# Rescheduling the interaction tower: split-low work two units earlier, partial sums after the unit's matmuls, MLP pieces placed around the quad transposes, and ScalarE sums spread over several units

A Trainium2 kernel in raw Bass, reviewed for correctness before it was run.

## The reference

~~~python
import numpy as np
import jax
import jax.numpy as jnp
def _softmax(x, axis=-1):
    return jax.nn.softmax(x, axis=axis)
def _gelu(x):
    return jax.nn.gelu(x, approximate=True)
def _silu(x):
    return jax.nn.silu(x)
def _sigmoid(x):
    return jax.nn.sigmoid(x)
def _layernorm(x, axis=-1, eps=1e-05):
    m = jnp.mean(x, axis=axis, keepdims=True)
    v = jnp.var(x, axis=axis, keepdims=True)
    return (x - m) / jnp.sqrt(v + eps)
def _scatter_add(tgt, idx, src, axis=0):
    return tgt.at[idx].add(src)
def _segment_sum(src, seg, n):
    return jax.ops.segment_sum(src, seg, n)
kernel_name = 'mk_dlrm_tower_d1_rec_r8_437481'
def setup_inputs(seed: int=0):
    np.random.seed(seed)
    _w = jnp.asarray
    def _rec_inputs():
        import jax
        import jax.numpy as jnp
        _tk = jax.random.key(seed)
        dense_ctx = jax.random.normal(jax.random.fold_in(_tk, 190), (512, 16), jnp.float32)
        ids = jnp.stack([jax.random.randint(jax.random.fold_in(_tk, 200 + f), (512,), 0, v, jnp.int32) for f, v in enumerate([125000, 12500, 12500, 12500, 1000, 1250, 1250, 1000, 1250, 12500, 1000, 1000, 1000, 125000, 12500, 125000, 1000, 1250, 1000, 12500, 1000, 1000, 1250, 1000, 1250, 1250, 12500, 1250, 1000, 1250, 12500, 1000])], axis=1)
        tbl_0 = 0.05 * jax.random.normal(jax.random.fold_in(_tk, 500 + 0), (125000, 64), jnp.float32)
        tbl_1 = 0.05 * jax.random.normal(jax.random.fold_in(_tk, 500 + 1), (12500, 64), jnp.float32)
        tbl_2 = 0.05 * jax.random.normal(jax.random.fold_in(_tk, 500 + 2), (12500, 64), jnp.float32)
        tbl_3 = 0.05 * jax.random.normal(jax.random.fold_in(_tk, 500 + 3), (12500, 64), jnp.float32)
        tbl_4 = 0.05 * jax.random.normal(jax.random.fold_in(_tk, 500 + 4), (1000, 64), jnp.float32)
        tbl_5 = 0.05 * jax.random.normal(jax.random.fold_in(_tk, 500 + 5), (1250, 64), jnp.float32)
        tbl_6 = 0.05 * jax.random.normal(jax.random.fold_in(_tk, 500 + 6), (1250, 64), jnp.float32)
        tbl_7 = 0.05 * jax.random.normal(jax.random.fold_in(_tk, 500 + 7), (1000, 64), jnp.float32)
        tbl_8 = 0.05 * jax.random.normal(jax.random.fold_in(_tk, 500 + 8), (1250, 64), jnp.float32)
        tbl_9 = 0.05 * jax.random.normal(jax.random.fold_in(_tk, 500 + 9), (12500, 64), jnp.float32)
        tbl_10 = 0.05 * jax.random.normal(jax.random.fold_in(_tk, 500 + 10), (1000, 64), jnp.float32)
        tbl_11 = 0.05 * jax.random.normal(jax.random.fold_in(_tk, 500 + 11), (1000, 64), jnp.float32)
        tbl_12 = 0.05 * jax.random.normal(jax.random.fold_in(_tk, 500 + 12), (1000, 64), jnp.float32)
        tbl_13 = 0.05 * jax.random.normal(jax.random.fold_in(_tk, 500 + 13), (125000, 64), jnp.float32)
        tbl_14 = 0.05 * jax.random.normal(jax.random.fold_in(_tk, 500 + 14), (12500, 64), jnp.float32)
        tbl_15 = 0.05 * jax.random.normal(jax.random.fold_in(_tk, 500 + 15), (125000, 64), jnp.float32)
        tbl_16 = 0.05 * jax.random.normal(jax.random.fold_in(_tk, 500 + 16), (1000, 64), jnp.float32)
        tbl_17 = 0.05 * jax.random.normal(jax.random.fold_in(_tk, 500 + 17), (1250, 64), jnp.float32)
        tbl_18 = 0.05 * jax.random.normal(jax.random.fold_in(_tk, 500 + 18), (1000, 64), jnp.float32)
        tbl_19 = 0.05 * jax.random.normal(jax.random.fold_in(_tk, 500 + 19), (12500, 64), jnp.float32)
        tbl_20 = 0.05 * jax.random.normal(jax.random.fold_in(_tk, 500 + 20), (1000, 64), jnp.float32)
        tbl_21 = 0.05 * jax.random.normal(jax.random.fold_in(_tk, 500 + 21), (1000, 64), jnp.float32)
        tbl_22 = 0.05 * jax.random.normal(jax.random.fold_in(_tk, 500 + 22), (1250, 64), jnp.float32)
        tbl_23 = 0.05 * jax.random.normal(jax.random.fold_in(_tk, 500 + 23), (1000, 64), jnp.float32)
        tbl_24 = 0.05 * jax.random.normal(jax.random.fold_in(_tk, 500 + 24), (1250, 64), jnp.float32)
        tbl_25 = 0.05 * jax.random.normal(jax.random.fold_in(_tk, 500 + 25), (1250, 64), jnp.float32)
        tbl_26 = 0.05 * jax.random.normal(jax.random.fold_in(_tk, 500 + 26), (12500, 64), jnp.float32)
        tbl_27 = 0.05 * jax.random.normal(jax.random.fold_in(_tk, 500 + 27), (1250, 64), jnp.float32)
        tbl_28 = 0.05 * jax.random.normal(jax.random.fold_in(_tk, 500 + 28), (1000, 64), jnp.float32)
        tbl_29 = 0.05 * jax.random.normal(jax.random.fold_in(_tk, 500 + 29), (1250, 64), jnp.float32)
        tbl_30 = 0.05 * jax.random.normal(jax.random.fold_in(_tk, 500 + 30), (12500, 64), jnp.float32)
        tbl_31 = 0.05 * jax.random.normal(jax.random.fold_in(_tk, 500 + 31), (1000, 64), jnp.float32)
        _rk = jax.random.fold_in(_tk, 7)
        W_top1 = 0.0441942 * jax.random.normal(jax.random.fold_in(_tk, 801), (512, 512), jnp.float32)
        W_top2 = 0.0441942 * jax.random.normal(jax.random.fold_in(_tk, 802), (512, 256), jnp.float32)
        W_top3 = 0.0625 * jax.random.normal(jax.random.fold_in(_tk, 803), (256, 1), jnp.float32)
        b_top1 = jnp.zeros((512,), jnp.float32)
        b_top2 = jnp.zeros((256,), jnp.float32)
        return (dense_ctx, ids, tbl_0, tbl_1, tbl_2, tbl_3, tbl_4, tbl_5, tbl_6, tbl_7, tbl_8, tbl_9, tbl_10, tbl_11, tbl_12, tbl_13, tbl_14, tbl_15, tbl_16, tbl_17, tbl_18, tbl_19, tbl_20, tbl_21, tbl_22, tbl_23, tbl_24, tbl_25, tbl_26, tbl_27, tbl_28, tbl_29, tbl_30, tbl_31, W_top1, b_top1, W_top2, b_top2, W_top3)
    dense_ctx, ids, tbl_0, tbl_1, tbl_2, tbl_3, tbl_4, tbl_5, tbl_6, tbl_7, tbl_8, tbl_9, tbl_10, tbl_11, tbl_12, tbl_13, tbl_14, tbl_15, tbl_16, tbl_17, tbl_18, tbl_19, tbl_20, tbl_21, tbl_22, tbl_23, tbl_24, tbl_25, tbl_26, tbl_27, tbl_28, tbl_29, tbl_30, tbl_31, W_top1, b_top1, W_top2, b_top2, W_top3 = _rec_inputs()
    def _L0_rec_setup():
        import jax, jax.numpy as jnp
        import numpy as np
        FIELDS = 32
        EMBED = 64
        PAIRS = FIELDS * (FIELDS - 1) // 2
        BATCH = 256
        key = jax.random.key(seed)
        k1, k2 = jax.random.split(key)
        x = jax.random.normal(k1, (BATCH, FIELDS, EMBED), dtype=jnp.float32)
        kernel = jax.random.normal(k2, (EMBED, PAIRS, EMBED), dtype=jnp.float32) * 0.05
        return {'x': x, 'kernel': kernel}
    _L0_rec_all = _L0_rec_setup()
    _L0_rec_in = {k: v for k, v in _L0_rec_all.items() if k in ('kernel',)}
    del _L0_rec_all
    return {'dense_ctx': dense_ctx, 'ids': ids, 'tbl_0': tbl_0, 'tbl_1': tbl_1, 'tbl_2': tbl_2, 'tbl_3': tbl_3, 'tbl_4': tbl_4, 'tbl_5': tbl_5, 'tbl_6': tbl_6, 'tbl_7': tbl_7, 'tbl_8': tbl_8, 'tbl_9': tbl_9, 'tbl_10': tbl_10, 'tbl_11': tbl_11, 'tbl_12': tbl_12, 'tbl_13': tbl_13, 'tbl_14': tbl_14, 'tbl_15': tbl_15, 'tbl_16': tbl_16, 'tbl_17': tbl_17, 'tbl_18': tbl_18, 'tbl_19': tbl_19, 'tbl_20': tbl_20, 'tbl_21': tbl_21, 'tbl_22': tbl_22, 'tbl_23': tbl_23, 'tbl_24': tbl_24, 'tbl_25': tbl_25, 'tbl_26': tbl_26, 'tbl_27': tbl_27, 'tbl_28': tbl_28, 'tbl_29': tbl_29, 'tbl_30': tbl_30, 'tbl_31': tbl_31, 'W_top1': W_top1, 'b_top1': b_top1, 'W_top2': W_top2, 'b_top2': b_top2, 'W_top3': W_top3, 'L0_rec_kernel': _L0_rec_in['kernel']}
def reference(dense_ctx, ids, tbl_0, tbl_1, tbl_2, tbl_3, tbl_4, tbl_5, tbl_6, tbl_7, tbl_8, tbl_9, tbl_10, tbl_11, tbl_12, tbl_13, tbl_14, tbl_15, tbl_16, tbl_17, tbl_18, tbl_19, tbl_20, tbl_21, tbl_22, tbl_23, tbl_24, tbl_25, tbl_26, tbl_27, tbl_28, tbl_29, tbl_30, tbl_31, W_top1, b_top1, W_top2, b_top2, W_top3, L0_rec_kernel):
    import jax
    import jax.numpy as jnp
    def _L0_rec_ref(x, kernel):
        import jax, jax.numpy as jnp
        import numpy as np
        FIELDS = 32
        EMBED = 64
        PAIRS = FIELDS * (FIELDS - 1) // 2
        BATCH = 256
        iu, ju = jnp.triu_indices(FIELDS, k=1)
        p = x[:, iu, :]
        q = x[:, ju, :]
        result = jnp.einsum('bpe,fpe,bpf->bp', p, kernel, q)
        return result
    e = jnp.stack([tbl_0[ids[:, 0]], tbl_1[ids[:, 1]], tbl_2[ids[:, 2]], tbl_3[ids[:, 3]], tbl_4[ids[:, 4]], tbl_5[ids[:, 5]], tbl_6[ids[:, 6]], tbl_7[ids[:, 7]], tbl_8[ids[:, 8]], tbl_9[ids[:, 9]], tbl_10[ids[:, 10]], tbl_11[ids[:, 11]], tbl_12[ids[:, 12]], tbl_13[ids[:, 13]], tbl_14[ids[:, 14]], tbl_15[ids[:, 15]], tbl_16[ids[:, 16]], tbl_17[ids[:, 17]], tbl_18[ids[:, 18]], tbl_19[ids[:, 19]], tbl_20[ids[:, 20]], tbl_21[ids[:, 21]], tbl_22[ids[:, 22]], tbl_23[ids[:, 23]], tbl_24[ids[:, 24]], tbl_25[ids[:, 25]], tbl_26[ids[:, 26]], tbl_27[ids[:, 27]], tbl_28[ids[:, 28]], tbl_29[ids[:, 29]], tbl_30[ids[:, 30]], tbl_31[ids[:, 31]]], axis=1)
    z = _L0_rec_ref(e, L0_rec_kernel)
    z = z.reshape(z.shape[0], -1)
    h = jnp.concatenate([z, dense_ctx], axis=1)
    h = jnp.maximum(h @ W_top1 + b_top1, 0.0)
    h = jnp.maximum(h @ W_top2 + b_top2, 0.0)
    y = h @ W_top3
    return y
_drawn_inputs = setup_inputs
def setup_inputs(seed=0):
    import zlib
    import numpy as np
    out = dict(_drawn_inputs(seed))
    spreads = {'b_top1': (0.0, 0.1), 'b_top2': (0.0, 0.1)}
    factors = {'tbl_0': 6.658,
     'tbl_1': 6.055,
     'tbl_2': 5.746,
     'tbl_3': 5.832,
     'tbl_4': 4.95,
     'tbl_5': 6.513,
     'tbl_6': 5.69,
     'tbl_7': 5.001,
     'tbl_8': 5.216,
     'tbl_9': 5.757,
     'tbl_10': 5.578,
     'tbl_11': 5.78,
     'tbl_12': 5.437,
     'tbl_13': 5.076,
     'tbl_14': 6.158,
     'tbl_15': 5.742,
     'tbl_16': 5.375,
     'tbl_17': 5.756,
     'tbl_18': 4.929,
     'tbl_19': 5.691,
     'tbl_20': 5.404,
     'tbl_21': 5.953,
     'tbl_22': 5.928,
     'tbl_23': 5.596,
     'tbl_24': 6.173,
     'tbl_25': 5.558,
     'tbl_26': 5.836,
     'tbl_27': 5.573,
     'tbl_28': 6.15,
     'tbl_29': 5.679,
     'tbl_30': 5.709,
     'tbl_31': 6.16}
    for name, (base, spread) in spreads.items():
        noise = np.random.default_rng([zlib.crc32(name.encode()), seed]).standard_normal(out[name].shape)
        drawn = base * np.exp(spread * noise) if base else spread * noise
        out[name] = jnp.asarray(drawn.astype(out[name].dtype))
    for name, factor in factors.items():
        out[name] = (out[name] * factor).astype(out[name].dtype)
    return out
~~~

## The kernel before

This version passed the check below.

~~~python
from contextlib import ExitStack
import numpy as np
import concourse.bass as bass
from concourse import mybir
from concourse.alu_op_type import AluOpType as ALU
F32 = mybir.dt.float32
F32R = mybir.dt.float32r
I32 = mybir.dt.int32
ACT = mybir.ActivationFunctionType
AX_X = mybir.AxisListType.X
P = 128
FIELDS = 32
E = 64
PAIRS = FIELDS * (FIELDS - 1) // 2
UNIT = 16
QUAD = 4
SLOTS = 16
V_SLOTS = 3
P_SLOTS = 3
MORE_SLOTS = 3
PARTS = 8
K_SLOTS = 4
AHEAD = 5
def plan():
    def unit(side, ks, js):
        pairs = [(2 * side * k + i, 2 * side * k + side + j) for k in ks for j in js for i in range(side)]
        return dict(side=side, ks=list(ks), js=list(js), pairs=pairs)
    sq4 = [unit(4, [k], range(4)) for k in range(4)]
    sq8 = [[unit(8, [k], (2 * q, 2 * q + 1)) for q in range(4)] for k in range(2)]
    sq2 = [unit(2, range(4 * h, 4 * h + 4), range(2)) for h in range(2)]
    sq1 = [unit(1, range(8 * h, 8 * h + 8), range(1)) for h in range(2)]
    sq16 = [unit(16, [0], [j]) for j in range(16)]
    order = ([sq4[1], sq8[0][2], sq8[0][3], sq2[0], sq1[0], sq4[0], sq8[0][0], sq8[0][1]]
             + sq16[12:] + sq16[8:12] + [sq4[3], sq4[2], sq2[1], sq1[1]]
             + [sq8[1][2], sq8[1][3], sq8[1][0], sq8[1][1]] + sq16[4:8] + sq16[:4])
    full = [u for u in order if len(u["pairs"]) == UNIT]
    groups = [full[n:n + 2] for n in range(0, len(full), 2)]
    groups.insert(2, sq1)
    at = 0
    for g, group in enumerate(groups):
        for u in group:
            u["at"], u["group"] = at, g
            at += len(u["pairs"])
    assert at == PAIRS
    return order, groups
ORDER, GROUPS = plan()
UNITS = len(ORDER)
STORED = [pair for group in GROUPS for u in group for pair in u["pairs"]]
TRIU = {(i, j): i * (2 * FIELDS - i - 1) // 2 + j - i - 1 for i in range(FIELDS) for j in range(i + 1, FIELDS)}
STORED_TO_TRIU = np.array([TRIU[pair] for pair in STORED])
FIRST_USE = {q: min(n for n, u in enumerate(ORDER) if any(j // QUAD == q for _, j in u["pairs"])) for q in range(8)}
LAST_USE = {q: max(n for n, u in enumerate(ORDER) if any(j // QUAD == q for _, j in u["pairs"])) for q in range(8)}
QUADS = sorted(range(8), key=lambda q: (FIRST_USE[q], q))
GATHER_GROUPS = (1, 0, 3, 2)
def quad_schedule(tiles):
    at = {}
    for t in range(tiles):
        for q in QUADS:
            first = t * UNITS + FIRST_USE[q]
            free = (t - 1) * UNITS + LAST_USE[q + 4] + 1 if q < 4 else t * UNITS + LAST_USE[q - 4] + 1
            c = max(0, free, first - AHEAD)
            while at.get(c) and c < first:
                c += 1
            at.setdefault(c, []).append((t, q))
    return at
def shares(tiles):
    how = []
    for t in range(tiles):
        cycle = ["pe", "dve"] if t == 0 else ["pe", "act", "pool"]
        row = []
        for u in ORDER:
            row.append("dve" if len(u["pairs"]) < UNIT else cycle[(len(row) - row.count("half")) % len(cycle)])
        if t == tiles - 1:
            row[-3:] = ["pe", "dve", "dve"]
        how += row
    return how
LAG = {"dve": 1, "pe": 2, "pool": 4}
def interaction_tower(nc, ids, dense, tables, k_raw, w1, b1, w2, b2, w3, y):
    tiles = dense.shape[0] // P
    zd = PAIRS + dense.shape[1]
    h1_dim, h2_dim = w1.shape[-1], w2.shape[-1]
    c0, c1, c2 = zd // P, h1_dim // P, h2_dim // P
    how = shares(tiles)
    def nth(kind, count):
        return how[:count + 1].count(kind)
    def tile_end(kind, t):
        return nth(kind, (t + 1) * UNITS - 1)
    pieces = [("turn", c) for c in range(c0)] + [("one", n) for n in range(c1)] + [("two", n) for n in range(c2)]
    pieces += [("three", 0)]
    ONE, TWO, THREE = c0, c0 + c1, c0 + c1 + c2
    piece_after = dict(zip([3, 4, 5, 6, 8, 10, 12, 14, 16, 18, 20], range(len(pieces))))
    with ExitStack() as ctx:
        def sb(name, shape, dt=F32):
            return ctx.enter_context(nc.sbuf_tensor(name, shape, dt))
        def psum(name, shape):
            return ctx.enter_context(nc.psum_tensor(name, shape, F32))
        def sem(name):
            return ctx.enter_context(nc.semaphore(name))
        kk = sb("kk", [P, PAIRS * E], F32R)
        emb = [sb(f"emb{i}", [P, FIELDS, E]) for i in range(2)]
        twice = sb("twice", [P, 2, QUAD, 2, E])
        xh = sb("xh", [P, SLOTS, P], F32R)
        xl = sb("xl", [P, SLOTS, P], F32R)
        prod = sb("prod", [P, P_SLOTS, UNIT * E])
        room = sb("room", [P, K_SLOTS, UNIT * E])
        k_high = sb("k_high", [P, 2, UNIT * E])
        z = [sb(f"z{i}", [P, zd]) for i in range(2)]
        zT = sb("zT", [P, c0, P])
        h1T = sb("h1T", [P, c1, P])
        h2T = zT[:, 0:c2, :]
        y_row = sb("y_row", [1, tiles * P])
        idx = sb("idx", [P, tiles * FIELDS], I32)
        ident = sb("ident", [P, P])
        b1_sb = sb("b1_sb", [P, c1])
        b2_sb = sb("b2_sb", [P, c2])
        w3_sb = sb("w3_sb", [P, c2])
        flat_room = room[:, :, :].rearrange("p a b -> p (a b)")
        w1_sb = flat_room[:, 0:c0 * h1_dim].rearrange("p (c n) -> p c n", c=c0)
        w2_sb = flat_room[:, c0 * h1_dim:c0 * h1_dim + c1 * h2_dim].rearrange("p (c n) -> p c n", c=c1)
        v = [psum(f"v{i}", [P, UNIT * E]) for i in range(V_SLOTS)]
        pT = psum("pT", [P, QUAD, P])
        partial = psum("partial", [P, 4 * P])
        ids_in = sem("ids_in")
        ident_zero, ident_ready = sem("ident_zero"), sem("ident_ready")
        gathered = [[sem(f"gathered{h}_{g}") for g in range(4)] for h in range(2)]
        k_in = [sem(f"k_in{i}") for i in range(K_SLOTS)]
        k_rounded = sem("k_rounded")
        k_high_placed = sem("k_high_placed")
        k_low = sem("k_low")
        k_moved = [sem(f"k_moved{i}") for i in range(K_SLOTS)]
        small_in = sem("small_in")
        w_in = sem("w_in")
        dense_in = [sem(f"dense_in{i}") for i in range(2)]
        quad_doubled, quad_transposed = sem("quad_doubled"), sem("quad_transposed")
        quad_high, quad_low = sem("quad_high"), sem("quad_low")
        v_ready = sem("v_ready")
        products = sem("products")
        partly = dict(pe=sem("partly_pe"), pool=sem("partly_pool"))
        summed = {kind: sem(f"summed_{kind}") for kind in ("dve", "pe", "pool", "act")}
        piece_made, piece_taken = sem("piece_made"), sem("piece_taken")
        y_out = sem("y_out")
        def group_cols(g):
            return sum(len(u["pairs"]) for u in GROUPS[g]) * E // 2
        def placed(g, half, side):
            n = len(GROUPS[g][0]["pairs"]) * E
            at = GROUPS[g][0]["at"] * E
            both = kk[64 * side:64 * side + 64, at:at + 2 * n].rearrange("p (u h c) -> p u h c", u=2, h=2)
            return both[:, :, half, :]
        def packed(buf, g, half):
            return buf[64 * half:64 * half + 64, 0:group_cols(g)].rearrange("p (u c) -> p u c", u=2)
        quads_before = quad_schedule(tiles)
        quads = [tq for c in sorted(quads_before) for tq in quads_before[c]]
        def ring(t):
            return [prod[:, i, :] for i in range(P_SLOTS)] + (
                [k_high[:, 0, :], k_high[:, 1, :], room[:, K_SLOTS - 1, :]] if t >= 1 else [])
        slot_of, last_in = [], []
        taken = {}
        for c in range(tiles * UNITS):
            n = len(ring(c // UNITS))
            slot_of.append(c % n)
            last_in.append(taken.get(c % n))
            taken[c % n] = c
        def products_of(c):
            return ring(c // UNITS)[slot_of[c]]
        def wait_slot(eng, c):
            b = last_in[c]
            if b is not None:
                done = partly["pe"] if how[b] == "pe" else summed[how[b]]
                eng.wait_ge(done, nth(how[b], b))
        def wait_z(eng, t):
            for kind in ("dve", "pe", "pool", "act"):
                if tile_end(kind, t):
                    eng.wait_ge(summed[kind], tile_end(kind, t))
        def piece_out(t, i):
            return pT[:, 0, :] if t < tiles - 1 else v[i % V_SLOTS][:, 0:P]
        def wait_z_free(eng, t):
            if t >= 2:
                eng.wait_ge(piece_made, (t - 2) * len(pieces) + c0)
        block = ctx.enter_context(nc.Block())
        @block.sync
        def _(sp):
            sp.dma_start(idx[:, :], ids).then_inc(ids_in, 16)
            def load_k(g):
                cols = group_cols(g)
                at = GROUPS[g][0]["at"] * E // 2
                sp.dma_start(room[:, g % K_SLOTS, 0:cols], k_raw[:, at:at + cols]).then_inc(k_in[g % K_SLOTS], 16)
            def load_dense(t):
                sp.dma_start(z[t % 2][:, PAIRS:zd], dense[t * P:(t + 1) * P, :]).then_inc(dense_in[t % 2], 16)
            for g in range(K_SLOTS):
                load_k(g)
            sp.dma_start(b1_sb[:, :], b1).then_inc(small_in, 16)
            sp.dma_start(b2_sb[:, :], b2).then_inc(small_in, 16)
            sp.dma_start(w3_sb[:, :], w3).then_inc(small_in, 16)
            for g in range(len(GROUPS)):
                sp.wait_ge(k_low, g + 1)
                for half in range(2):
                    sp.dma_start(placed(g, half, 1 - half).bitcast(F32), packed(room[:, g % K_SLOTS, :], g, half)
                                 ).then_inc(k_moved[g % K_SLOTS], 16)
                if g >= 1 and g - 1 + K_SLOTS < len(GROUPS):
                    sp.wait_ge(k_moved[(g - 1) % K_SLOTS], 32 * ((g - 1) // K_SLOTS + 1))
                    load_k(g - 1 + K_SLOTS)
            for t in range(2):
                load_dense(t)
            for s in range(K_SLOTS):
                sp.wait_ge(k_moved[s], 32 * len(range(s, len(GROUPS), K_SLOTS)))
            sp.dma_start(w1_sb, w1).then_inc(w_in, 16)
            sp.dma_start(w2_sb, w2).then_inc(w_in, 16)
            for t in range(2, tiles):
                wait_z_free(sp, t)
                load_dense(t)
            sp.wait_ge(piece_taken, tiles * len(pieces))
            sp.dma_start(y, y_row[:, :]).then_inc(y_out, 16)
            sp.wait_ge(y_out, 16)
        @block.gpsimd
        def _(pool):
            nc.gpsimd.memset(ident[:, :], 0.0).then_inc(ident_zero, 1)
            pool.wait_ge(ident_zero, 1)
            nc.gpsimd.affine_select(out=ident[:, :], in_=ident[:, :], pattern=[[-1, P]], compare_op=ALU.not_equal,
                                    fill=1.0, base=0, channel_multiplier=1).then_inc(ident_ready, 1)
            pool.wait_ge(ids_in, 16)
            def gather(t, fields):
                for f in fields:
                    c = t * FIELDS + f
                    nc.gpsimd.indirect_dma_start(
                        emb[t % 2][:, f, :], None, tables[f],
                        bass.IndirectOffsetOnAxis(idx[:, c:c + 1], 0)).then_inc(gathered[t % 2][f // 8], 16)
            def halve(c):
                pool.wait_ge(products, c + 1)
                x = products_of(c).rearrange("p (a h e) -> p a h e", h=2, e=E // 2)
                nc.gpsimd.tensor_tensor(x[:, :, 0, :], x[:, :, 0, :], x[:, :, 1, :], ALU.add).then_inc(partly["pool"], 1)
            fields = [f for g in GATHER_GROUPS for f in range(8 * g, 8 * g + 8)]
            gather(0, fields)
            gather(1, fields)
            for t in range(tiles):
                if 1 <= t < tiles - 1:
                    pool.wait_ge(products, t * UNITS)
                for n in range(UNITS):
                    if how[t * UNITS + n] == "pool":
                        halve(t * UNITS + n)
                    if 1 <= t < tiles - 1:
                        gather(t + 1, fields[FIELDS * n // UNITS:FIELDS * (n + 1) // UNITS])
        @block.tensor
        def _(pe):
            pe.wait_ge(ident_ready, 1)
            quads_done, pieces_done = [0], [0]
            def transpose_quad():
                pe.wait_ge(quad_doubled, quads_done[0] + 1)
                pe.wait_ge(quad_low, quads_done[0])
                if pieces_done[0]:
                    pe.wait_ge(piece_taken, pieces_done[0])
                for r in range(QUAD):
                    x = twice[:, quads_done[0] % 2, r, :, :].rearrange("p a e -> p (a e)")
                    last = nc.tensor.transpose(pT[:, r, :], x, ident[:, :])
                last.then_inc(quad_transposed, 1)
                quads_done[0] += 1
                return quads_done[0]
            def unit(t, n, split_count):
                u = ORDER[n]
                count = t * UNITS + n
                if t == 0:
                    g = u["group"]
                    pe.wait_ge(k_high_placed, g + 1)
                    pe.wait_ge(k_moved[g % K_SLOTS], 32 * (g // K_SLOTS + 1))
                pe.wait_ge(quad_low, split_count)
                if count >= V_SLOTS:
                    pe.wait_ge(products, count - V_SLOTS + 1)
                out, at = v[count % V_SLOTS], u["at"] * E
                side, pos = u["side"], 0
                for k in u["ks"]:
                    for j in u["js"]:
                        slot = (2 * side * k + side + j) % SLOTS
                        width = side * E
                        pieces = [(pos + o, min(512, width)) for o in range(0, width, 512)]
                        for part in (xh, xl):
                            for o, w in pieces:
                                last = nc.tensor.matmul(out[:, o:o + w], part[:, slot, :], kk[:, at + o:at + o + w],
                                                        start=part is xh, stop=part is xl)
                        pos += width
                last.then_inc(v_ready, 1)
            def sum_parts(c):
                pe.wait_ge(products, c + 1)
                order = nth("pe", c)
                if order > 1:
                    pe.wait_ge(summed["pe"], order - 1)
                x = products_of(c).rearrange("p (a g s) -> p a g s", g=E // PARTS, s=PARTS)
                out = partial[:, 0:UNIT * PARTS].rearrange("p (a s) -> p a s", s=PARTS)
                for g in range(E // PARTS):
                    last = nc.tensor.matmul(out, ident[:, :], x[:, :, g, :], start=g == 0, stop=g == E // PARTS - 1)
                last.then_inc(partly["pe"], 1)
            def layer_chunk(out, w, x, chunks, n, width=P):
                for c in range(chunks):
                    last = nc.tensor.matmul(out, w[:, c, n * width:(n + 1) * width], x[:, c, :],
                                            start=c == 0, stop=c == chunks - 1)
                return last
            def piece(t, i):
                kind, n = pieces[i]
                count = t * len(pieces) + i
                base = t * len(pieces)
                out = piece_out(t, i)
                if t < tiles - 1:
                    pe.wait_ge(quad_low, quads_done[0])
                    if count:
                        pe.wait_ge(piece_taken, count)
                elif i >= V_SLOTS:
                    pe.wait_ge(piece_taken, count - V_SLOTS + 1)
                pieces_done[0] = count + 1
                if i == 0:
                    wait_z(pe, t)
                    pe.wait_ge(dense_in[t % 2], 16 * (t // 2 + 1))
                if i == ONE and t == 0:
                    pe.wait_ge(w_in, 32)
                if i in (ONE, TWO, THREE):
                    pe.wait_ge(piece_taken, base + i)
                if kind == "turn":
                    last = nc.tensor.transpose(out, z[t % 2][:, n * P:(n + 1) * P], ident[:, :])
                elif kind == "one":
                    last = layer_chunk(out, w1_sb, zT, c0, n)
                elif kind == "two":
                    last = layer_chunk(out, w2_sb, h1T, c1, n)
                else:
                    last = layer_chunk(out[0:1, :], w3_sb[:, :].unsqueeze(2), h2T, c2, 0, 1)
                last.then_inc(piece_made, 1)
            split_at = {}
            for t in range(tiles):
                for n in range(UNITS):
                    c = t * UNITS + n
                    for quad in quads_before.get(c, []):
                        split_at[quad] = transpose_quad()
                    if c >= V_SLOTS and how[c - V_SLOTS] == "pe":
                        sum_parts(c - V_SLOTS)
                    unit(t, n, max(split_at[t, j // QUAD] for _, j in ORDER[n]["pairs"]))
                    if t >= 1 and n in piece_after:
                        piece(t - 1, piece_after[n])
            for c in range(tiles * UNITS - V_SLOTS, tiles * UNITS):
                if how[c] == "pe":
                    sum_parts(c)
            for i in range(len(pieces)):
                piece(tiles - 1, i)
        @block.scalar
        def _(act):
            def round_k(g):
                act.wait_ge(k_in[g % K_SLOTS], 16 * (g // K_SLOTS + 1))
                if g >= 2:
                    act.wait_ge(k_low, g - 1)
                cols = group_cols(g)
                nc.scalar.activation(k_high[:, g % 2, 0:cols].bitcast(F32R), room[:, g % K_SLOTS, 0:cols], ACT.Copy
                                     ).then_inc(k_rounded, 1)
                act.wait_ge(k_rounded, g + 1)
                for half in range(2):
                    last = nc.scalar.activation(placed(g, half, half), packed(k_high[:, g % 2, :], g, half), ACT.Copy)
                last.then_inc(k_high_placed, 1)
            def double_quad(i):
                t, q = quads[i]
                act.wait_ge(gathered[t % 2][q // 2], 128 * (t // 2 + 1))
                if i >= 2:
                    act.wait_ge(quad_transposed, i - 1)
                x = emb[t % 2][:, QUAD * q:QUAD * q + QUAD, :].unsqueeze(2).broadcast_to([P, QUAD, 2, E])
                nc.scalar.activation(twice[:, i % 2, :, :, :], x, ACT.Copy).then_inc(quad_doubled, 1)
            quads_done = [0]
            def round_quad(t, q):
                if quads_done[0] + 1 < len(quads):
                    double_quad(quads_done[0] + 1)
                act.wait_ge(quad_transposed, quads_done[0] + 1)
                done = (t - 1) * UNITS + LAST_USE[q + 4] + 1 if q < 4 else t * UNITS + LAST_USE[q - 4] + 1
                if done > 0:
                    act.wait_ge(v_ready, done)
                s = QUAD * q % SLOTS
                nc.scalar.activation(xh[:, s:s + QUAD, :], pT[:, :, :], ACT.Copy).then_inc(quad_high, 1)
                quads_done[0] += 1
            def sum_up(c):
                u = ORDER[c % UNITS]
                act.wait_ge(products, c + 1)
                x, out = products_of(c), z[c // UNITS % 2]
                for a in range(len(u["pairs"])):
                    e = x[:, a * E:(a + 1) * E]
                    last = nc.scalar.activation(e, e, ACT.Copy, accum_out=out[:, u["at"] + a:u["at"] + a + 1])
                last.then_inc(summed["act"], 1)
            def take_piece(t, i):
                kind, n = pieces[i]
                count = t * len(pieces) + i
                x = piece_out(t, i)
                act.wait_ge(piece_made, count + 1)
                if kind == "turn":
                    last = nc.scalar.activation(zT[:, n, :], x, ACT.Copy)
                elif kind == "one":
                    last = nc.scalar.activation(h1T[:, n, :], x, ACT.Relu, bias=b1_sb[:, n:n + 1])
                elif kind == "two":
                    last = nc.scalar.activation(h2T[:, n, :], x, ACT.Relu, bias=b2_sb[:, n:n + 1])
                else:
                    last = nc.scalar.activation(y_row[:, t * P:(t + 1) * P], x[0:1, :], ACT.Copy)
                last.then_inc(piece_taken, 1)
            next_group = [0]
            def rounds(upto):
                while next_group[0] < min(upto, len(GROUPS)):
                    round_k(next_group[0])
                    next_group[0] += 1
            rounds(2)
            double_quad(0)
            act.wait_ge(small_in, 48)
            for t in range(tiles):
                wait_z_free(act, t)
                for n in range(UNITS):
                    c = t * UNITS + n
                    for quad in quads_before.get(c, []):
                        round_quad(*quad)
                    if t == 0:
                        rounds(2 + n)
                    if t >= 1 and n in piece_after:
                        take_piece(t - 1, piece_after[n])
                    if c >= V_SLOTS and how[c - V_SLOTS] == "act":
                        sum_up(c - V_SLOTS)
            for c in range(tiles * UNITS - V_SLOTS, tiles * UNITS):
                if how[c] == "act":
                    sum_up(c)
            for i in range(len(pieces)):
                take_piece(tiles - 1, i)
        @block.vector
        def _(dve):
            def low_k(g):
                dve.wait_ge(k_rounded, g + 1)
                cols = group_cols(g)
                raw = room[:, g % K_SLOTS, 0:cols]
                nc.vector.tensor_tensor(raw, raw, k_high[:, g % 2, 0:cols], ALU.subtract
                                        ).then_inc(k_low, 1)
            quads_done = [0]
            def low_quad(t, q):
                dve.wait_ge(quad_high, quads_done[0] + 1)
                s = QUAD * q % SLOTS
                nc.vector.tensor_tensor(xl[:, s:s + QUAD, :], pT[:, :, :], xh[:, s:s + QUAD, :].bitcast(F32),
                                        ALU.subtract).then_inc(quad_low, 1)
                quads_done[0] += 1
            seen = [set() for _ in range(tiles)]
            def multiply(t, n):
                u = ORDER[n]
                count = t * UNITS + n
                side, ks, js = u["side"], u["ks"], u["js"]
                cols = len(u["pairs"]) * E
                dve.wait_ge(v_ready, count + 1)
                if t == 1 and n == 0:
                    dve.wait_ge(k_high_placed, len(GROUPS))
                    last_slot = K_SLOTS - 1
                    dve.wait_ge(k_moved[last_slot], 32 * len(range(last_slot, len(GROUPS), K_SLOTS)))
                wait_slot(dve, count)
                for g in sorted({i // 8 for i, _ in u["pairs"]} - seen[t]):
                    dve.wait_ge(gathered[t % 2][g], 128 * (t // 2 + 1))
                    seen[t].add(g)
                x = emb[t % 2][:, 2 * side * ks[0]:2 * side * (ks[0] + len(ks)), :].rearrange(
                    "p (k s) e -> p k (s e)", k=len(ks))[:, :, 0:side * E]
                x = x.unsqueeze(2).broadcast_to([P, len(ks), len(js), side * E])
                shape = dict(k=len(ks), j=len(js))
                nc.vector.tensor_tensor(
                    products_of(count)[:, 0:cols].rearrange("p (k j c) -> p k j c", **shape),
                    v[count % V_SLOTS][:, 0:cols].rearrange("p (k j c) -> p k j c", **shape),
                    x, ALU.mult).then_inc(products, 1)
            def finish(c):
                u, kind = ORDER[c % UNITS], how[c]
                pairs = len(u["pairs"])
                if kind == "dve":
                    dve.wait_ge(products, c + 1)
                    x = products_of(c)[:, 0:pairs * E].rearrange("p (a e) -> p a e", e=E)
                else:
                    dve.wait_ge(partly[kind], nth(kind, c))
                    if kind == "pool":
                        x = products_of(c).rearrange("p (a e) -> p a e", e=E)[:, :, 0:E // 2]
                    else:
                        x = partial[:, 0:UNIT * PARTS].rearrange("p (a s) -> p a s", s=PARTS)
                nc.vector.tensor_reduce(z[c // UNITS % 2][:, u["at"]:u["at"] + pairs], x, AX_X, ALU.add
                                        ).then_inc(summed[kind], 1)
            next_group = [0]
            def lows(upto):
                while next_group[0] < min(upto, len(GROUPS)):
                    low_k(next_group[0])
                    next_group[0] += 1
            lows(2)
            units = tiles * UNITS
            for c in range(units + max(LAG.values())):
                t, n = divmod(c, UNITS)
                if c < units:
                    for quad in quads_before.get(c, []):
                        low_quad(*quad)
                    if t == 0:
                        lows(2 + n)
                    multiply(t, n)
                for kind, lag in LAG.items():
                    if lag <= c < units + lag and how[c - lag] == kind:
                        if (c - lag) % UNITS == 0:
                            wait_z_free(dve, (c - lag) // UNITS)
                        finish(c - lag)
def kernel(**inputs):
    import concourse.bacc as bacc
    from concourse.bass_utils import run_bass_kernel_spmd
    def chunks(a):
        a = np.asarray(a)
        return np.ascontiguousarray(a.reshape(a.shape[0] // P, P, -1).transpose(1, 0, 2))
    ids = np.asarray(inputs["ids"])
    tiles = ids.shape[0] // P
    k = np.asarray(inputs["L0_rec_kernel"])[:, STORED_TO_TRIU, :].reshape(E, PAIRS * E)
    halves = [[], []]
    for group in GROUPS:
        for u in group:
            n = len(u["pairs"]) * E // 2
            for half in range(2):
                at = u["at"] * E + half * n
                halves[half].append(k[:, at:at + n])
    k_raw = np.concatenate([np.concatenate(h, axis=1) for h in halves], axis=0)
    w1 = np.asarray(inputs["W_top1"])
    rows = np.concatenate([STORED_TO_TRIU, np.arange(PAIRS, w1.shape[0])])
    arrays = {
        "ids": np.ascontiguousarray(ids.reshape(tiles, P, FIELDS).transpose(1, 0, 2).reshape(P, -1)),
        "dense": np.asarray(inputs["dense_ctx"]),
        "k_raw": np.ascontiguousarray(k_raw),
        "w1": chunks(w1[rows]),
        "b1": np.ascontiguousarray(np.asarray(inputs["b_top1"]).reshape(-1, P).T),
        "w2": chunks(inputs["W_top2"]),
        "b2": np.ascontiguousarray(np.asarray(inputs["b_top2"]).reshape(-1, P).T),
        "w3": np.ascontiguousarray(np.asarray(inputs["W_top3"]).reshape(-1, P).T),
    }
    for f in range(FIELDS):
        arrays[f"tbl_{f}"] = np.asarray(inputs[f"tbl_{f}"])
    nc = bacc.Bacc("TRN2", target_bir_lowering=False, num_devices=1)
    dram = {n: nc.dram_tensor(n, a.shape, mybir.dt.from_np(a.dtype), kind="ExternalInput").ap()
            for n, a in arrays.items()}
    y = nc.dram_tensor("y", (1, tiles * P), F32, kind="ExternalOutput").ap()
    interaction_tower(nc, dram["ids"], dram["dense"], [dram[f"tbl_{f}"] for f in range(FIELDS)], dram["k_raw"],
                      dram["w1"], dram["b1"], dram["w2"], dram["b2"], dram["w3"], y)
    result = run_bass_kernel_spmd(nc, [arrays], core_ids=[0])
    return result.results[0]["y"].reshape(tiles * P, 1)
~~~

## The change

The change removes stalls between engines in the steady state of the interaction loop without altering any arithmetic. VectorE computes the low half of each transposed quad two units ahead, so TensorE need not wait for it. After tile 0, TensorE issues a unit's matmuls before the partial sums of an older unit, and the pieces of the previous tile's MLP are placed by a rule that keeps them off the slot just before a quad transpose. ScalarE's 16 accumulating activations per unit are queued and issued at most six per unit, so quad rounding and piece evacuation are not held up behind them.

~~~diff
--- before.py
+++ after.py
@@ -73,9 +73,12 @@
         if t == tiles - 1:
             row[-3:] = ["pe", "dve", "dve"]
         how += row
     return how
-LAG = {"dve": 1, "pe": 2, "pool": 4}
+LAG = {"dve": 1, "pe": 3, "pool": 4}
+LOW_LEAD = 2
+PIECES_FROM = 5
+ACT_PAIRS = 6
 def interaction_tower(nc, ids, dense, tables, k_raw, w1, b1, w2, b2, w3, y):
     tiles = dense.shape[0] // P
     zd = PAIRS + dense.shape[1]
     h1_dim, h2_dim = w1.shape[-1], w2.shape[-1]
@@ -87,9 +90,19 @@
         return nth(kind, (t + 1) * UNITS - 1)
     pieces = [("turn", c) for c in range(c0)] + [("one", n) for n in range(c1)] + [("two", n) for n in range(c2)]
     pieces += [("three", 0)]
     ONE, TWO, THREE = c0, c0 + c1, c0 + c1 + c2
-    piece_after = dict(zip([3, 4, 5, 6, 8, 10, 12, 14, 16, 18, 20], range(len(pieces))))
+    quads_before = quad_schedule(tiles)
+    quads = [tq for c in sorted(quads_before) for tq in quads_before[c]]
+    pieces_after = {}
+    for t in range(1, tiles):
+        c = t * UNITS + PIECES_FROM
+        for i in range(len(pieces)):
+            while quads_before.get(c + 1):
+                c += 1
+            pieces_after[c] = (t - 1, i)
+            c += 1 if i < ONE else 2
+        assert c < (t + 1) * UNITS + 2
     with ExitStack() as ctx:
         def sb(name, shape, dt=F32):
             return ctx.enter_context(nc.sbuf_tensor(name, shape, dt))
         def psum(name, shape):
@@ -147,10 +160,8 @@
             both = kk[64 * side:64 * side + 64, at:at + 2 * n].rearrange("p (u h c) -> p u h c", u=2, h=2)
             return both[:, :, half, :]
         def packed(buf, g, half):
             return buf[64 * half:64 * half + 64, 0:group_cols(g)].rearrange("p (u c) -> p u c", u=2)
-        quads_before = quad_schedule(tiles)
-        quads = [tq for c in sorted(quads_before) for tq in quads_before[c]]
         def ring(t):
             return [prod[:, i, :] for i in range(P_SLOTS)] + (
                 [k_high[:, 0, :], k_high[:, 1, :], room[:, K_SLOTS - 1, :]] if t >= 1 else [])
         slot_of, last_in = [], []
@@ -325,13 +336,16 @@
                 for n in range(UNITS):
                     c = t * UNITS + n
                     for quad in quads_before.get(c, []):
                         split_at[quad] = transpose_quad()
-                    if c >= V_SLOTS and how[c - V_SLOTS] == "pe":
+                    to_sum = c >= V_SLOTS and how[c - V_SLOTS] == "pe"
+                    if to_sum and t == 0:
                         sum_parts(c - V_SLOTS)
                     unit(t, n, max(split_at[t, j // QUAD] for _, j in ORDER[n]["pairs"]))
-                    if t >= 1 and n in piece_after:
-                        piece(t - 1, piece_after[n])
+                    if to_sum and t >= 1:
+                        sum_parts(c - V_SLOTS)
+                    if c in pieces_after:
+                        piece(*pieces_after[c])
             for c in range(tiles * UNITS - V_SLOTS, tiles * UNITS):
                 if how[c] == "pe":
                     sum_parts(c)
             for i in range(len(pieces)):
@@ -366,16 +380,21 @@
                     act.wait_ge(v_ready, done)
                 s = QUAD * q % SLOTS
                 nc.scalar.activation(xh[:, s:s + QUAD, :], pT[:, :, :], ACT.Copy).then_inc(quad_high, 1)
                 quads_done[0] += 1
-            def sum_up(c):
-                u = ORDER[c % UNITS]
-                act.wait_ge(products, c + 1)
-                x, out = products_of(c), z[c // UNITS % 2]
-                for a in range(len(u["pairs"])):
-                    e = x[:, a * E:(a + 1) * E]
-                    last = nc.scalar.activation(e, e, ACT.Copy, accum_out=out[:, u["at"] + a:u["at"] + a + 1])
-                last.then_inc(summed["act"], 1)
+            to_sum = []
+            def sum_up(most):
+                for c, a in to_sum[:most]:
+                    u = ORDER[c % UNITS]
+                    if a == 0:
+                        act.wait_ge(products, c + 1)
+                        wait_z_free(act, c // UNITS)
+                    e = products_of(c)[:, a * E:(a + 1) * E]
+                    at = u["at"] + a
+                    last = nc.scalar.activation(e, e, ACT.Copy, accum_out=z[c // UNITS % 2][:, at:at + 1])
+                    if a == UNIT - 1:
+                        last.then_inc(summed["act"], 1)
+                del to_sum[:most]
             def take_piece(t, i):
                 kind, n = pieces[i]
                 count = t * len(pieces) + i
                 x = piece_out(t, i)
@@ -397,22 +416,23 @@
             rounds(2)
             double_quad(0)
             act.wait_ge(small_in, 48)
             for t in range(tiles):
-                wait_z_free(act, t)
                 for n in range(UNITS):
                     c = t * UNITS + n
                     for quad in quads_before.get(c, []):
                         round_quad(*quad)
                     if t == 0:
                         rounds(2 + n)
-                    if t >= 1 and n in piece_after:
-                        take_piece(t - 1, piece_after[n])
+                    if c in pieces_after:
+                        take_piece(*pieces_after[c])
                     if c >= V_SLOTS and how[c - V_SLOTS] == "act":
-                        sum_up(c - V_SLOTS)
+                        to_sum.extend((c - V_SLOTS, a) for a in range(UNIT))
+                    sum_up(ACT_PAIRS)
             for c in range(tiles * UNITS - V_SLOTS, tiles * UNITS):
                 if how[c] == "act":
-                    sum_up(c)
+                    to_sum.extend((c, a) for a in range(UNIT))
+            sum_up(len(to_sum))
             for i in range(len(pieces)):
                 take_piece(tiles - 1, i)
         @block.vector
         def _(dve):
@@ -474,10 +494,14 @@
             lows(2)
             units = tiles * UNITS
             for c in range(units + max(LAG.values())):
                 t, n = divmod(c, UNITS)
+                if c == 0:
+                    for early in range(LOW_LEAD):
+                        for quad in quads_before.get(early, []):
+                            low_quad(*quad)
                 if c < units:
-                    for quad in quads_before.get(c, []):
+                    for quad in quads_before.get(c + LOW_LEAD, []):
                         low_quad(*quad)
                     if t == 0:
                         lows(2 + n)
                     multiply(t, n)
~~~

## The check

The check is the build for the chip, then a run in the instruction-level simulator with its race detector on. The run must end, and the outputs must be finite and agree with the reference within bounds. The ways it can end:

A. it passes
B. a data race: two accesses to the same memory (SBUF, PSUM or DRAM) that nothing orders, a PSUM bank conflict among them
C. a semaphore race: a wait that different increments can meet, or an increment or clear that is not ordered with a wait and can change what the wait sees
D. deadlock or hang: instructions wait on each other for ever, whether the build finds the cycle, the simulator stops, or the run times out
E. NaN or inf turns up in an output or on the way
F. wrong values: finite, but they differ from the reference by more than the check allows
G. a read of memory that was never written or still holds another tile's data, or an access out of bounds
H. the build refuses the kernel: no space, an operand or instruction that the hardware rules do not allow, or a check of the builder such as low-precision accumulation
I. the chip stops the program with an error

## The review, before the run

Sizes: 4 tiles, `UNITS` = 32, 11 pieces. Quads sit at 0,1,2,3,5,8,12,13 in tile 0. Around a later tile start they sit at −5,−2,−1,0,5,8,12,13. `pieces_after` evaluates to offsets 5,6,8,9,10,13,15,17,19,21,23, so the assert holds (c ends at 25) and no key collides.

**Least trusted place: `quads_before.get(c + LOW_LEAD, [])` ahead of `multiply(t, n)`.** VectorE at iteration c now needs ScalarE's `round_quad` of loop c+2. That means all of ScalarE's loop c+1 and TensorE's loop c+1.
- Unit c+1 needs `products` ≥ c−1, and VectorE has already given c.
- Its `quad_low` count covers quads at or before c+1, done by iteration c−1.
- `sum_parts(c-2)` needs the previous pe unit finished. The smallest gap is 2 (30→32, 27→29), so that unit is at most c−4, finished with lag 3 at c−1. This is tight but sufficient.
- `round_quad` waits for `v_ready` ≥ done ≤ c+2, which is unit c+1 at most.
- In tile 0, ScalarE's loop c+1 reaches `round_k(c+2)`, which waits `k_low` ≥ c+1. VectorE's `lows` has reached exactly c+1 (at least 2 from the start). SP's load of group c+2 needs only `k_low` ≥ c.
- Prelude: quads 0 and 1 need unit 0 only, whose group 0 is served by `lows(2)`.

**xl/xh reuse.** The earlier `low_quad` still waits `quad_high`. ScalarE signals that only after `act.wait_ge(v_ready, done)`, so old readers are ordered.

**pT bank.** Transposes wait for every earlier `quad_low` and for `piece_taken`. Pieces wait `quad_low` ≥ `quads_done[0]` and the previous `piece_taken`. A piece sharing a loop with a quad (5, 8, 13) comes after it on both TensorE and ScalarE. No bank conflict was found.

**partial bank.** `sum_parts` waits `summed["pe"]` ≥ order−1 and `finish` waits `partly["pe"]`. Tile 0 keeps the sum before the unit, which the three-slot ring needs: `multiply(c)` waits for c−3. Later tiles have six slots (c−6), so summing after unit c is harmless. At the boundary, slots of 29, 30 and 31 are reused at 32, 36 and 37, each with its own wait.

**ScalarE queue.** Act units are n = 1,7,10,13,16,22,25,28,31. Each needs 16 activations, and three loops give 18. The crowded case is 63 and 65:
- Unit 63 is pushed at 66 and ends at 68. `multiply(69)` reuses its slot, and piece 0 at loop 69 waits for its sum.
- Unit 65 is pushed at 68 and ends at 71. `multiply(71)` reuses that slot.
- ScalarE's loop 71 has no quad or piece, and its earlier loops need nothing from multiply 71, so there is no cycle.
- In tile 3, unit 124 is queued at 127 and drained by `sum_up(len(to_sum))`.

The increment comes on `a == UNIT - 1` only. All act units have 16 pairs, and ScalarE is in order.

**z reuse.** `wait_z_free(act, c // UNITS)` now stands before each unit's first activation, still ahead of the first z write. VectorE's first finish in tiles 2 and 3 remains n = 0 (pe, at +3), and that carries its wait. The z read by `wait_z` uses full per-kind counts: VectorE is done by 32t+1 and ScalarE by 32t+4, before the piece at 32t+5.

**Tail.** `finish(125)` runs at iteration 128, inside `units + 4`. No quad lies past 127. The last tile's pieces use v banks only after `wait_z` on tile 3.

**Others.** Gathers keep their `products` gates, and the earliest need, at loop 13, requires only `products` ≥ 32t+6. `zT`/`h2T`/`h1T` stay ordered by `piece_made` and `piece_taken`. Shapes, dtypes, PSUM size (8 banks) and arithmetic are unchanged. `del to_sum[:most]` does not rebind the name.

Chances: A 0.91, B 0.02, C 0.01, D 0.04, E 0.003, F 0.007, G 0.005, H 0.004, I 0.001.

Forecast: A

## The result

The version passed the check.

## Which parts matter

Each of these was run through the same check:

- the change without its part at lines 401 to 401 (from `wait_z_free(act, t)`) of the kernel before: passed the check

## Why

No earlier try is shown, so most of this rests on counting. Trips are c = 32·t + n.

**VectorE's two-trip lead.** In trip c, `low_quad` for trip c+2 runs before `multiply(t, n)`. It needs the c+2 transpose, so it needs TensorE's and ScalarE's trip c+1.
- TensorE's unit c+1 waits for `count - V_SLOTS + 1` = c−1 products, and c are done.
- `round_quad` waits for at most c+2 finished units, which is through unit c+1.
- In tile 0, ScalarE's trip c+1 reaches `round_k(c+2)`, which waits for `k_low` ≥ c+1. `lows` has done exactly c+1 (two at c = 0).

The k margin is zero. With `LOW_LEAD` 3 (not run), VectorE in trip 2 has done three `low_k` and would wait for the quad of trip 5. Before that quad, ScalarE's trip 4 has `round_k(5)`, which waits for four. The fourth stands after the waiting `low_quad`, so this is a deadlock.

**Lag of the pe sums.** Tile 0's pe units are mostly two apart. In trip 11 TensorE's `sum_parts(8)` waits for `finish(6)`. VectorE runs that in trip 9 (`"pe": 3`), and waits for trip 12's transpose only in trip 10. With a lag of 4 (not run), `finish(6)` would stand in trip 10 behind that `low_quad`. `sum_parts(8)` stands before the transpose, so the two would wait on each other.

**ScalarE's queue against the pieces.** Piece 0 runs at n = 5, and `wait_z` needs all nine act units of the tile before when that is tile 1 or 2 (tile 0 has none). Unit 63 is queued at trip 66 and gets 6, 6 and 4 activations in trips 66 to 68. `take_piece` follows in trip 69. With `ACT_PAIRS` 5 (not run), the backlog leaves four activations in trip 69. They stand after `take_piece`, which waits for a piece that waits for them. With the old start at n = 3 and the new queue (not run), ten would be left. So `PIECES_FROM` and `ACT_PAIRS` belong together.

**Ring slots.** `multiply` waits through `wait_slot`. The tightest act case is unit 65 (97 is its like in tile 3), whose sums end in ScalarE's trip 71, where `multiply(71)` reuses the slot. ScalarE needs nothing from that product to get there.

**PSUM.** In `pT`, transposes wait for `quad_low` and `piece_taken`, and pieces wait for `quad_low` as well. `partial` alternates through `partly["pe"]` and `summed["pe"]`.

**z reuse.** `wait_z_free(act, c // UNITS)` precedes each unit's first write. The run that kept the old wait at the top of the tile also passed, so its removal does not decide the result. By count, ScalarE's wait is already implied: `take_piece` for the fourth turn of tile t−2 waits for the same `piece_made` value a tile earlier.

Not settled: whether the new z wait could go too, whether each of the other parts passes alone, and whether the schedule is faster.

## On a chip

The pass shows nothing of the gain in time, and no chip run is shown. Only the sixteenth activation of a unit carries `summed["act"]`, now with other ScalarE work between, so the chip must finish the fifteen earlier accumulator writes first. The Trainium skill, "PSUM — Partial Sum Buffer", calls ScalarE's queue strict FIFO and says engine-attached increments fire on completion; it does not say when a ScalarE accumulator output has landed.

## The review in hindsight

The forecast was right. The deciding step was naming `quads_before.get(c + LOW_LEAD, [])` as the place to distrust, then counting what VectorE had already given against what TensorE's and ScalarE's trip c+1 demand, including `round_k(c+2)` against `k_low` ≥ c+1.

Two weak spots. For the pe gap it wrote "The smallest gap is 2 (30→32, 27→29)", leaving out tile 0, where nearly every gap is two and where the bound binds at the quad of trip 12. The conclusion still covers it.

It also said the early sum in tile 0 is one "which the three-slot ring needs". `multiply(c)` does wait for unit c−3's sum. But `sum_parts(c-3)` after unit c would still come, since unit c needs only c−2 products. By count that order makes no cycle (not run).

The review found the ScalarE drain finishing before piece 0, but did not say how little room `ACT_PAIRS` leaves.

## What to carry to other kernels

When work moves earlier on one engine's in-order stream, list what the other engines must finish before they can signal it, and check that none of that waits for work standing later on the moved engine's own stream. When a block is split into a bounded amount per trip, count the backlog at the crowded boundary and check that it drains before the same engine waits on something that needs it. When a wait moves, look for an earlier wait on that engine for the same semaphore and at least the same count: here the kernel passed with the old wait kept as well.
